# Edge-feature Gram matrix for the batch norm accumulated during the edge-slot pass instead of the node pass

A Trainium2 kernel in raw Bass, reviewed for correctness before it was run.

## The reference

~~~python
import numpy as np
import jax
import jax.numpy as jnp
def _softmax(x, axis=-1):
    return jax.nn.softmax(x, axis=axis)
def _gelu(x):
    return jax.nn.gelu(x, approximate=True)
def _silu(x):
    return jax.nn.silu(x)
def _sigmoid(x):
    return jax.nn.sigmoid(x)
def _layernorm(x, axis=-1, eps=1e-05):
    m = jnp.mean(x, axis=axis, keepdims=True)
    v = jnp.var(x, axis=axis, keepdims=True)
    return (x - m) / jnp.sqrt(v + eps)
def _scatter_add(tgt, idx, src, axis=0):
    return tgt.at[idx].add(src)
def _segment_sum(src, seg, n):
    return jax.ops.segment_sum(src, seg, n)
kernel_name = 'mk_gnn_resnorm_d2_gnn_r32_a782fe'
def setup_inputs(seed: int=0):
    np.random.seed(seed)
    _w = jnp.asarray
    def _rec_inputs():
        import jax
        import jax.numpy as jnp
        _gk = jax.random.key(seed)
        x = -0.0008691 + 1 * jax.random.normal(jax.random.fold_in(_gk, 1), (50000, 128), jnp.float32)
        src = jax.random.randint(jax.random.fold_in(_gk, 2), (25000,), 0, 50000, jnp.int32)
        dst = jax.random.randint(jax.random.fold_in(_gk, 3), (25000,), 0, 50000, jnp.int32)
        _o = jnp.argsort(dst, stable=True)
        src = src[_o]
        dst = dst[_o]
        edge_attr_96 = 5.93493e-05 + 1.00006 * jax.random.normal(jax.random.fold_in(_gk, 12), (25000, 96), jnp.float32)
        return (x, src, dst, edge_attr_96)
    x, src, dst, edge_attr_96 = _rec_inputs()
    def _L0_gnn_setup():
        import jax, jax.numpy as jnp
        import numpy as np
        N, D, H = (10000, 128, 128)
        E = 20000
        EPS = 1e-05
        def _layer_norm(x, g, b):
            mu = jnp.mean(x, axis=-1, keepdims=True)
            var = jnp.mean((x - mu) ** 2, axis=-1, keepdims=True)
            return (x - mu) * jax.lax.rsqrt(var + EPS) * g + b
        def _scatter_mean(x_t, src, dst, n):
            msgs = x_t[src]
            agg = jax.ops.segment_sum(msgs, dst, num_segments=n)
            deg = jax.ops.segment_sum(jnp.ones_like(dst, dtype=x_t.dtype), dst, num_segments=n)
            return agg / jnp.clip(deg, 1.0)[:, None]
        key = jax.random.key(seed)
        ks = jax.random.split(key, 8)
        x = jax.random.normal(ks[0], (N, D), dtype=jnp.float32)
        edge_index = jax.random.randint(ks[1], (2, E), 0, N, dtype=jnp.int64)
        s = 1.0 / np.sqrt(H)
        W1 = jax.random.uniform(ks[2], (D, H), jnp.float32, -s, s)
        b1 = jnp.zeros((H,), jnp.float32)
        g1 = jnp.ones((H,), jnp.float32)
        be1 = jnp.zeros((H,), jnp.float32)
        W2 = jax.random.uniform(ks[3], (H, H), jnp.float32, -s, s)
        b2 = jnp.zeros((H,), jnp.float32)
        g2 = jnp.ones((H,), jnp.float32)
        be2 = jnp.zeros((H,), jnp.float32)
        Wo = jax.random.uniform(ks[4], (H, D), jnp.float32, -s, s)
        bo = jnp.zeros((D,), jnp.float32)
        return dict(subgraph_embeddings=x, edge_index=edge_index, W1=W1, b1=b1, g1=g1, be1=be1, W2=W2, b2=b2, g2=g2, be2=be2, Wo=Wo, bo=bo)
    _L0_gnn_all = _L0_gnn_setup()
    _L0_gnn_in = {k: v for k, v in _L0_gnn_all.items() if k in ('W1', 'b1', 'g1', 'be1', 'W2', 'b2', 'g2', 'be2', 'Wo', 'bo')}
    del _L0_gnn_all
    def _L1_gnn_setup():
        import jax, jax.numpy as jnp
        import numpy as np
        N_NODES = 50000
        N_EDGES = 25000
        D_NODE_IN, D_EDGE, D_GRAPH = (128, 96, 64)
        HIDDEN, D_NODE_OUT = (256, 128)
        NUM_GRAPHS = 64
        BN_EPS = 1e-05
        key = jax.random.key(seed)
        ks = jax.random.split(key, 10)
        d_in = D_NODE_IN + D_EDGE + D_GRAPH
        return {'x': jax.random.normal(ks[0], (N_NODES, D_NODE_IN), jnp.float32), 'edge_index': jax.random.randint(ks[1], (2, N_EDGES), 0, N_NODES, jnp.int64), 'edge_attr': jax.random.normal(ks[2], (N_EDGES, D_EDGE), jnp.float32), 'u': jax.random.normal(ks[3], (NUM_GRAPHS, D_GRAPH), jnp.float32), 'batch': jnp.sort(jax.random.randint(ks[4], (N_NODES,), 0, NUM_GRAPHS, jnp.int64)), 'W1': jax.random.normal(ks[5], (d_in, HIDDEN), jnp.float32) / np.sqrt(d_in), 'b1': jnp.zeros((HIDDEN,), jnp.float32), 'gamma': jnp.ones((HIDDEN,), jnp.float32), 'beta': jnp.zeros((HIDDEN,), jnp.float32), 'W2': jax.random.normal(ks[6], (HIDDEN, D_NODE_OUT), jnp.float32) / np.sqrt(HIDDEN), 'b2': jnp.zeros((D_NODE_OUT,), jnp.float32)}
    _L1_gnn_all = _L1_gnn_setup()
    _L1_gnn_in = {k: v for k, v in _L1_gnn_all.items() if k in ('u', 'W1', 'b1', 'gamma', 'beta', 'W2', 'b2')}
    del _L1_gnn_all
    return {'x': x, 'src': src, 'dst': dst, 'edge_attr_96': edge_attr_96, 'L0_gnn_W1': _L0_gnn_in['W1'], 'L0_gnn_b1': _L0_gnn_in['b1'], 'L0_gnn_g1': _L0_gnn_in['g1'], 'L0_gnn_be1': _L0_gnn_in['be1'], 'L0_gnn_W2': _L0_gnn_in['W2'], 'L0_gnn_b2': _L0_gnn_in['b2'], 'L0_gnn_g2': _L0_gnn_in['g2'], 'L0_gnn_be2': _L0_gnn_in['be2'], 'L0_gnn_Wo': _L0_gnn_in['Wo'], 'L0_gnn_bo': _L0_gnn_in['bo'], 'L1_gnn_u': _L1_gnn_in['u'], 'L1_gnn_W1': _L1_gnn_in['W1'], 'L1_gnn_b1': _L1_gnn_in['b1'], 'L1_gnn_gamma': _L1_gnn_in['gamma'], 'L1_gnn_beta': _L1_gnn_in['beta'], 'L1_gnn_W2': _L1_gnn_in['W2'], 'L1_gnn_b2': _L1_gnn_in['b2']}
def reference(x, src, dst, edge_attr_96, L0_gnn_W1, L0_gnn_b1, L0_gnn_g1, L0_gnn_be1, L0_gnn_W2, L0_gnn_b2, L0_gnn_g2, L0_gnn_be2, L0_gnn_Wo, L0_gnn_bo, L1_gnn_u, L1_gnn_W1, L1_gnn_b1, L1_gnn_gamma, L1_gnn_beta, L1_gnn_W2, L1_gnn_b2):
    import jax
    import jax.numpy as jnp
    def _L0_gnn_ref(subgraph_embeddings, edge_index, W1, b1, g1, be1, W2, b2, g2, be2, Wo, bo):
        import jax, jax.numpy as jnp
        import numpy as np
        N, D, H = (10000, 128, 128)
        E = 20000
        EPS = 1e-05
        def _layer_norm(x, g, b):
            mu = jnp.mean(x, axis=-1, keepdims=True)
            var = jnp.mean((x - mu) ** 2, axis=-1, keepdims=True)
            return (x - mu) * jax.lax.rsqrt(var + EPS) * g + b
        def _scatter_mean(x_t, src, dst, n):
            msgs = x_t[src]
            agg = jax.ops.segment_sum(msgs, dst, num_segments=n)
            deg = jax.ops.segment_sum(jnp.ones_like(dst, dtype=x_t.dtype), dst, num_segments=n)
            return agg / jnp.clip(deg, 1.0)[:, None]
        x0 = subgraph_embeddings
        n = x0.shape[0]
        src, dst = (edge_index[0], edge_index[1])
        x_t = x0 @ W1 + b1
        x_t = _scatter_mean(x_t, src, dst, n)
        x = jax.nn.relu(_layer_norm(x_t, g1, be1))
        x_t = x @ W2 + b2
        x_t = _scatter_mean(x_t, src, dst, n)
        x = jax.nn.relu(_layer_norm(x + x_t, g2, be2))
        return x @ Wo + bo + x0
    def _L1_gnn_ref(x, edge_index, edge_attr, u, batch, W1, b1, gamma, beta, W2, b2):
        import jax, jax.numpy as jnp
        import numpy as np
        N_NODES = 50000
        N_EDGES = 25000
        D_NODE_IN, D_EDGE, D_GRAPH = (128, 96, 64)
        HIDDEN, D_NODE_OUT = (256, 128)
        NUM_GRAPHS = 64
        BN_EPS = 1e-05
        col = edge_index[1]
        n = x.shape[0]
        sums = jax.ops.segment_sum(edge_attr, col, num_segments=n)
        cnt = jax.ops.segment_sum(jnp.ones((edge_attr.shape[0], 1), edge_attr.dtype), col, num_segments=n)
        e_aggr = sums / jnp.maximum(cnt, 1.0)
        h = jnp.concatenate([x, e_aggr, u[batch]], axis=1)
        h = h @ W1 + b1
        mu = jnp.mean(h, axis=0)
        var = jnp.mean((h - mu) ** 2, axis=0)
        h = (h - mu) * jax.lax.rsqrt(var + BN_EPS) * gamma + beta
        h = jax.nn.relu(h)
        return h @ W2 + b2
    edge_index = jnp.stack([src, dst])
    batch0 = jnp.zeros((50000,), jnp.int32)
    x = _layernorm(x + _L0_gnn_ref(x, edge_index, L0_gnn_W1, L0_gnn_b1, L0_gnn_g1, L0_gnn_be1, L0_gnn_W2, L0_gnn_b2, L0_gnn_g2, L0_gnn_be2, L0_gnn_Wo, L0_gnn_bo), axis=-1)
    x = _layernorm(x + _L1_gnn_ref(x, edge_index, edge_attr_96, L1_gnn_u, batch0, L1_gnn_W1, L1_gnn_b1, L1_gnn_gamma, L1_gnn_beta, L1_gnn_W2, L1_gnn_b2), axis=-1)
    return x
_drawn_inputs = setup_inputs
def setup_inputs(seed=0):
    import zlib
    import numpy as np
    out = dict(_drawn_inputs(seed))
    spreads = {'L0_gnn_b1': (0.0, 0.277),
     'L0_gnn_g1': (1.0, 0.574),
     'L0_gnn_be1': (0.0, 0.1),
     'L0_gnn_b2': (0.0, 0.581),
     'L0_gnn_g2': (1.0, 0.2),
     'L0_gnn_be2': (0.0, 0.559),
     'L0_gnn_bo': (0.0, 0.1),
     'L1_gnn_b1': (0.0, 2.0),
     'L1_gnn_gamma': (1.0, 0.2),
     'L1_gnn_beta': (0.0, 0.1),
     'L1_gnn_b2': (0.0, 0.1)}
    factors = {'L1_gnn_u': 64.0}
    for name, (base, spread) in spreads.items():
        noise = np.random.default_rng([zlib.crc32(name.encode()), seed]).standard_normal(out[name].shape)
        drawn = base * np.exp(spread * noise) if base else spread * noise
        out[name] = jnp.asarray(drawn.astype(out[name].dtype))
    for name, factor in factors.items():
        out[name] = (out[name] * factor).astype(out[name].dtype)
    return out
~~~

## The kernel before

This version passed the check below.

Parts that the change does not touch are left out, as marked.

~~~python
import concourse.bass as bass
from concourse import mybir
from contextlib import ExitStack
def wait(eng, sem, value):
    if isinstance(value, int) and value <= 0:
        return
    eng.wait_ge(sem, value)
NB = 4
def unit(n, nb=NB):
    return n, n % nb, n // nb + 1
def shift(t, d, nb=NB):
    n, b, f = t
    return n + d, (b + d) % nb, f + (b + d) // nb
def pipeline(eng, total, body, nb=NB):
    loops = total // nb
    for n in range(nb):
        body(unit(n, nb))
    with eng.Fori(1, loops - 1) as i:
        for b in range(nb):
            body((i * nb + b, b, i + 1))
    for n in range((loops - 1) * nb, total):
        body(unit(n, nb))
# ... lines 23 to 26 left out
def build_gnn(nc, x, src, dst, ea, W1, b1, g1, be1, W2, b2, g2, be2, Wo, bo,
              u, V1, c1, gamma, beta, V2, c2, out):
    f32, i32, bf16, f32r = mybir.dt.float32, mybir.dt.int32, mybir.dt.bfloat16, mybir.dt.float32r
    ALU = mybir.AluOpType
    ACT = mybir.ActivationFunctionType
    P = 128
    N, D = x.shape
    E, DE = ea.shape
    H = V1.shape[1]
    DU = u.shape[1]
    EPS = 1e-5
    TG = 4
    GE = TG * P
    GROUPS = -(-E // GE)
    EP = GROUPS * GE
    TILES = GROUPS * TG
    TQ = TILES // 2
    SKIP = 60000
    FILL_A, FILL_R = 23, 17
    NT = P * FILL_R * FILL_A
    assert N <= 1 << 16 and EP < 1 << 20
    assert NT >= N and E < EP and TILES % 2 == 0
    YW = D + DE
    BR = 5
    BLK = P * BR
    BLOCKS = N // BLK
    REST = N - BLOCKS * BLK
    UNITS = BLOCKS + 1
    assert 0 < REST <= P
    src_s = nc.dram_tensor("src_sorted", [EP], i32).ap()
    dst_s = nc.dram_tensor("dst_sorted", [EP + 2], i32).ap()
    deg_s = nc.dram_tensor("degree_by_slot", [EP], f32).ap()
    NO_EDGE = EP
    x1_slot = nc.dram_tensor("x1_by_slot", [EP + 1, D], f32).ap()
    ye_tab = nc.dram_tensor("y_e_by_node", [NT, YW], f32).ap()
# ... lines 62 to 64 left out
    with ctx:
        def sb(name, shape, dt=f32):
            return ctx.enter_context(nc.sbuf_tensor(name, shape, dt))
        def sem(name):
            return ctx.enter_context(nc.semaphore(name))
# ... lines 70 to 90 left out
        gamma_col = sb("gamma_col", [P, 2])
        beta_col = sb("beta_col", [P, 2])
        src_idx = sb("src_idx", [P, TILES], i32)
        src_col = sb("src_col", [P, TILES])
        src_neg = sb("src_neg", [P, TILES])
        x1_idx = sb("x1_idx", [P, TILES], i32)
        put_idx = sb("put_idx", [P, TILES], i32)
        dst_col = sb("dst_col", [P, TILES], i32)
        rdeg = sb("rdeg", [P, TILES])
        de2 = sb("de2", [P, TILES])
        turns = sem("turns")
        def hold(eng):
            eng.sem_inc(turns, 1)
        ye_filled = sem("ye_table_filled")
        fills = ExitStack()
        fill_ye = fills.enter_context(nc.sbuf_tensor("fill_ye", [P, FILL_R, YW], f32))
        deg = fills.enter_context(nc.sbuf_tensor("deg", [TQ, 2 * P], f32))
        x1c = fills.enter_context(nc.sbuf_tensor("x1c", [P, D], f32))
        tile_dst = fills.enter_context(nc.sbuf_tensor("tile_dst", [TQ, 2, P + 1], i32))
        diff_hi = fills.enter_context(nc.sbuf_tensor("diff_hi", [TQ, 2, P + 1], bf16))
        diff_lo = fills.enter_context(nc.sbuf_tensor("diff_lo", [TQ, 2, P + 1], bf16))
        with ExitStack() as st:
            def tb(name, shape, dt=f32):
                return st.enter_context(nc.sbuf_tensor(name, shape, dt))
            def ps(name):
                return st.enter_context(nc.psum_tensor(name, [P, 512], f32))
# ... lines 117 to 170 left out
            RT = (TQ - 1).bit_length() % 2
# ... lines 172 to 185 left out
            with nc.Block() as block:
# ... lines 187 to 210 left out
                def _(act):
# ... lines 212 to 233 left out
                    act.activation(x2t[:, :], ps_t[:, 0:D], ACT.Relu, bias=be2_col[:, :],
                                   scale=g2_col[:, :]).then_inc(c_act, 1)
                @block.tensor
                def _(pe):
# ... lines 238 to 260 left out
                def _(dve):
# ... lines 262 to 278 left out
                    step(dve.bn_aggr(mv[:, :], st6[:, :]))
                    dve.tensor_scalar(rs[:, :], mv[:, 1:2], EPS, None, ALU.add).then_inc(c_var, 1)
                    dve.memset(fill_ye[:, :, D:YW], 0.0)
                    dve.wait_ge(loaded, 16 * len(weights))
                    dve.wait_ge(c_std, 1)
                    step(dve.reciprocal(rs[:, :], rs[:, :]))
                    dve.tensor_scalar(x2n[:, :], x1c[:, :], mv[:, 0:1], rs[:, :], ALU.subtract,
                                      ALU.mult).then_inc(c_norm, 1)
                    dve.wait_ge(c_y, 1)
                    step(dve.tensor_tensor(yc[:, :], ps_y[:, 0:D], bo_bc[:, :], ALU.add))
# ... lines 289 to 293 left out
                    dve.scalar_tensor_tensor(put_f[:, :], same[:, :], float(SKIP), dst_f[:, :], ALU.mult,
                                             ALU.add).then_inc(idx_f, 1)
                    dve.wait_ge(idx_t, 1)
                    for k, t in enumerate((src_idx, dst_col, put_idx)):
# ... lines 298 to 318 left out
                    k = running_max(firstT, TQ)
                    assert k == RT
                    dve.sem_inc(carry_ok, 1)
                    dve.wait_ge(carry_t, 1)
                    step(dve.tensor_copy(first_in[:, :], ps_t[0:TQ, 2 * P:2 * P + 1]))
                    step(dve.tensor_scalar(first[1][:, :], first[0][:, :], first_in[:, :], -1.0, ALU.max,
                                           ALU.mult))
                    dve.scalar_tensor_tensor(deg[:, :], first[1][:, :], 1.0, pos[:, :], ALU.add, ALU.add
                                             ).then_inc(deg_ok, 1)
                    dve.wait_ge(deg_t, 1)
                    for j in range(2):
                        last = dve.tensor_copy(degc[:, j:TILES:2], ps_y[:, (1 + j) * P:(1 + j) * P + TQ])
                    step(last)
                    dve.reciprocal(rdeg[:, :], degc[:, :])
                    dve.scalar_tensor_tensor(de2[:, :], degc[:, :], EPS, degc[:, :], ALU.mult, ALU.mult)
        def load_rows(eng, drow, row_in, match, n, b, f):
            wait(eng, match, n - NB + 1)
            hold(eng)
            eng.dma_start(drow[b][:, :], dst_s[bass.ds(n * GE, GE + 1)].rearrange("(o n) -> o n", o=1)
                          .to_broadcast([P, GE + 1])).then_inc(row_in[b], 16)
        def matches(dve, drow, row_in, S, Q, summed, carried, match, n, b, f):
            dve.wait_ge(row_in[b], 16 * f)
            wait(dve, summed, n - NB + 1)
            for c in carried:
                wait(dve, c, TG * (n - NB + 1))
            cur = drow[b][:, 1:1 + GE].rearrange("p (t n) -> p t n", n=P)
            own = dst_col[:, bass.ds(n * TG, TG)].rearrange("p (t o) -> p t o", o=1)
            before = drow[b][:, 0:GE:P].rearrange("p (t o) -> p t o", o=1)
            dve.tensor_tensor(S[b][:, :, :], cur, own.to_broadcast([P, TG, P]), ALU.is_equal)
            dve.tensor_tensor(Q[b][:, :, :], cur, before.to_broadcast([P, TG, P]),
                              ALU.is_equal).then_inc(match, 1)
        def carry(dve, sums, Q, psum, done, parts, n, b):
# ... lines 351 to 356 left out
            return tile
        def copy_idx(act, at, idx, used, idx_copied, n, b, f):
            wait(act, used[b], 64 * (f - 1))
            act.activation(idx[b][:, :], at[:, bass.ds(n * TG, TG)], ACT.Copy).then_inc(idx_copied, 1)
        def gather(pool, table, top, idx, idx_copied, rows, gat, summed, n, b, f):
            wait(pool, summed, n - NB + 1)
# ... lines 363 to 380 left out
        with ExitStack() as st:
            def tb(name, shape, dt=f32):
                return [st.enter_context(nc.sbuf_tensor(f"{name}_a{b}", shape, dt)) for b in range(NB)]
            def ps(name):
                return [st.enter_context(nc.psum_tensor(f"{name}_a{b}", [P, 512], f32)) for b in range(2)]
# ... lines 386 to 390 left out
            S = tb("S", [P, TG, P])
            Q = tb("Q", [P, TG, P])
            G = tb("G", [TQ, 2, GE], bf16)
# ... lines 394 to 408 left out
            psV = [st.enter_context(nc.psum_tensor(f"psV_a{b}", [P, 1024], f32)) for b in range(2)]
# ... lines 410 to 432 left out
            SEARCH = 5
# ... lines 434 to 436 left out
            with nc.Block() as block:
# ... lines 438 to 477 left out
                def _(pool):
                    def get(n, b, f):
                        gather(pool, x[:, :], N - 1, idx, idx_copied, xg, gat, summed, n, b, f)
                    def affine(n, b, f):
                        pool.wait_ge(n_done, n + 1)
                        hold(pool)
                        pool.tensor_tensor(z[b][:, :, :], z[b][:, :, :], bc(g1_bc[:, :], P, TG),
                                           ALU.mult).then_inc(zg, 1)
                        pool.wait_ge(zg, n + 1)
                        hold(pool)
                        pool.tensor_tensor(z[b][:, :, :], z[b][:, :, :], bc(be1_bc[:, :], P, TG),
                                           ALU.add).then_inc(zb, 1)
                    def body(t):
                        staged(GROUPS, get, t, 3)
# ... lines 492 to 573 left out
                def _(dve):
                    dve.memset(aT[NB - 1][:, TG - 1, :], 0.0).then_inc(primed, 1)
                    dve.wait_ge(primed, 1)
                    def match_up(n, b, f):
                        matches(dve, drow, row_in, S, Q, summed, [aT_done], match, n, b, f)
                    def chain(n, b, f, between=None):
                        dve.wait_ge(match, n + 1)
                        dve.wait_ge(summed, n + 1)
# ... lines 582 to 605 left out
                    def variance(n, b, f):
                        dve.wait_ge(small, 3 * n + 2)
                        dve.tensor_tensor(var[b][:, :], mv[b][:, :, 1], de2[:, bass.ds(n * TG, TG)],
                                          ALU.add).then_inc(small, 1)
                    def rstd(n, b, f):
                        dve.wait_ge(std_done, n + 1)
                        dve.reciprocal(r[b][:, :], var[b][:, :]).then_inc(r1_done, 1)
                        dve.wait_ge(r1_done, n + 1)
                        dve.scalar_tensor_tensor(nmr[b][:, :], mv[b][:, :, 0], -1.0, r[b][:, :], ALU.mult,
                                                 ALU.mult).then_inc(r_done, 1)
                    def count(n, b, f):
                        dve.wait_ge(tiles_done, n + 1)
# ... lines 618 to 622 left out
                    def find_sums(n, b, f):
                        dve.wait_ge(le_done, n + 1)
                        dve.wait_ge(sg_done, n + 1)
                        dve.scalar_tensor_tensor(hit[b][:, :], n_le[b][:, :], 2.0, n_sg[b][:, :], ALU.mult,
                                                 ALU.add).then_inc(look, 1)
                        for h in range(2):
                            at = h * 512 + P
# ... lines 630 to 633 left out
                    def find_hits(n, b, f):
                        dve.wait_ge(look, SEARCH * n + 1)
                        dve.tensor_scalar(hit[b][:, :], hit[b][:, :], P + 0.5, None, ALU.is_ge).then_inc(look, 1)
                    def find_slots(n, b, f):
                        dve.wait_ge(look, SEARCH * n + 3)
                        dve.tensor_tensor(slots[b][:, :], slots[b][:, :], hit[b][:, :], ALU.mult
                                          ).then_inc(look, 1)
                    def find_end(n, b, f):
                        dve.wait_ge(look, SEARCH * n + 4)
                        dve.tensor_scalar(x1_idx[:, bass.ds(n * TG, TG)], slots[b][:, :], float(NO_EDGE), None,
                                          ALU.add).then_inc(look, 1)
                    def body(t):
                        chain(*t, between=lambda j: staged(GROUPS, lambda *m: stats(*m, j), t, -1))
# ... lines 647 to 664 left out
        with ExitStack() as st:
            def tb(name, shape, dt=f32):
                return [st.enter_context(nc.sbuf_tensor(f"{name}_b{b}", shape, dt)) for b in range(NB)]
            def ps(name, n=1):
                return [st.enter_context(nc.psum_tensor(f"{name}_b{b}", [P, 512], f32)) for b in range(n)]
# ... lines 670 to 676 left out
            S = tb("S", [P, TG, P])
            Q = tb("Q", [P, TG, P])
            aT = tb("aT", [P, TG, P])
            eT = tb("eT", [DE, TG, P])
            st6 = tb("st6", [P, TG, 6])
            mv = tb("mv", [P, TG, 2])
            var = tb("var", [P, TG])
            r = tb("r", [P, TG])
            nmr = tb("nmr", [P, TG])
            v = tb("v", [P, TG, D])
            n2 = tb("n2", [P, TG, D])
            x2T = tb("x2T", [P, TG, P])
            ye = tb("ye", [P, TG, YW])
            psA, psE = ps("psA", 2), ps("psE", 2)
            psZ, psT, psX, psY = ps("psZ")[0], ps("psT")[0], ps("psX")[0], ps("psY")[0]
            row_in = sems("b_dst_row_loaded")
            more_in = sems("b_edge_attr_x1_degree_loaded")
            gat = sems("b_x1_gathered")
            put = sems("b_rows_scattered")
            idx_copied = sem("b_idx_copied")
            pidx_copied = sem("b_put_idx_copied")
            match = sem("b_match_ready")
            summed = sem("b_tile_sums_ready")
# ... lines 700 to 705 left out
            std_done = sem("b_std_ready")
            r1_done = sem("b_rstd_ready")
            r_done = sem("b_rstd_and_shift_ready")
            n_done = sem("b_normed")
            nt_done = sem("b_normed_transposed")
            x2_done = sem("b_x2_ready")
            y_done = sem("b_y_product_ready")
            ye_y = sem("b_row_y_part_ready")
            ye_e = sem("b_row_edge_part_ready")
            primed = sem("b_carry_zeroed")
            WHOLE, PART = divmod(E - (GROUPS - 1) * GE, P)
            assert WHOLE > 0 and PART > 0 and GROUPS > NB
            def is_last(n):
                return isinstance(n, int) and n == GROUPS - 1
            with nc.Block() as block:
                @block.sync
                def _(sp):
                    def loads(n, b, f):
                        load_rows(sp, drow, row_in, match, n, b, f)
                        wait(sp, summed, n - NB + 1)
                        wait(sp, v_done, n - NB + 1)
                        hold(sp)
                        if is_last(n):
                            sp.dma_start(eg[b][:, 0:WHOLE, :], ea[n * GE:n * GE + WHOLE * P, :]
                                         .rearrange("(t p) c -> p t c", p=P)).then_inc(more_in[b], 16)
                            sp.dma_start(eg[b][0:PART, WHOLE, :], ea[E - PART:E, :]).then_inc(more_in[b], 16)
                        else:
                            sp.dma_start(eg[b][:, :, :], ea[bass.ds(n * GE, GE), :]
# ... lines 734 to 761 left out
                def _(pe):
                    def sums(n, b, f):
# ... lines 764 to 768 left out
                        for j in range(TG):
                            pe.matmul(psA[b % 2][:, j * P:(j + 1) * P], xg[b][:, j, :], S[b][:, j, :],
                                      start=True, stop=True)
                            last = pe.matmul(psE[b % 2][0:DE, j * P:(j + 1) * P], eg[b][:, j, :], S[b][:, j, :],
                                             start=True, stop=True)
                        last.then_inc(summed, 1)
                    def product(n, b, f):
                        pe.wait_ge(aT_done, TG * (n + 1))
                        pe.wait_ge(more_in[b], 48 * f + (16 if is_last(n) else 0))
                        wait(pe, v_done, n)
                        for j in range(TG):
                            o = psZ[:, j * D:(j + 1) * D]
                            pe.matmul(o, aT[b][:, j, :], w2[:, :], start=True, stop=False)
                            last = pe.matmul(o, degr[b][:, j * P:(j + 1) * P], b2_row[:, :], start=False,
                                             stop=True)
                        last.then_inc(z_done, 1)
                        pe.wait_ge(eT_done, TG * (n + 1))
                        wait(pe, ye_e, n)
                        for j in range(TG):
                            last = pe.transpose(psT[:, j * DE:(j + 1) * DE], eT[b][:, j, :], ident[0:DE, 0:DE])
                        last.then_inc(et_done, 1)
                    def turn(n, b, f):
                        pe.wait_ge(n_done, n + 1)
                        wait(pe, x2_done, n)
                        for j in range(TG):
                            last = pe.transpose(psX[:, j * P:(j + 1) * P], n2[b][:, j, :], ident[:, :])
                        last.then_inc(nt_done, 1)
                    def outp(n, b, f):
                        pe.wait_ge(x2_done, n + 1)
                        wait(pe, ye_y, n)
                        for j in range(TG):
                            last = pe.matmul(psY[:, j * D:(j + 1) * D], x2T[b][:, j, :], wo[:, :],
                                             start=True, stop=True)
                        last.then_inc(y_done, 1)
                    def body(t):
                        staged(GROUPS, turn, t, -2)
                        staged(GROUPS, sums, t, 1)
                        staged(GROUPS, outp, t, -2)
                        product(*t)
                    sums(*unit(0))
                    pipeline(pe, GROUPS, body)
                    for n in range(GROUPS - 2, GROUPS):
                        turn(*unit(n))
                        outp(*unit(n))
                @block.scalar
                def _(act):
                    def norm(n, b, f):
                        act.wait_ge(r_done, n + 1)
                        wait(act, nt_done, n - NB + 1)
                        for j in range(TG):
                            last = act.activation(n2[b][:, j, :], v[b][:, j, :], ACT.Identity,
                                                  bias=nmr[b][:, j:j + 1], scale=r[b][:, j:j + 1])
                        last.then_inc(n_done, 1)
                    def relu(n, b, f):
                        act.wait_ge(nt_done, n + 1)
                        act.activation(x2T[b][:, :, :].rearrange("p t n -> p (t n)"), psX[:, :], ACT.Relu,
                                       bias=be2_col[:, :], scale=g2_col[:, :]).then_inc(x2_done, 1)
                    def edge_mean(n, b, f):
                        wait(act, put[b], 64 * (f - 1))
                        act.wait_ge(et_done, n + 1)
                        for j in range(TG):
                            last = act.activation(ye[b][:, j, D:YW], psT[:, j * DE:(j + 1) * DE], ACT.Copy,
                                                  scale=rdeg[:, bass.ds(n * TG + j, 1)])
                        last.then_inc(ye_e, 1)
                    def root(n, b, f):
                        act.wait_ge(small, 3 * (n + 1))
                        act.activation(var[b][:, :], var[b][:, :], ACT.Sqrt).then_inc(std_done, 1)
                    def body(t):
                        staged(GROUPS, relu, t, -2)
                        staged(GROUPS, edge_mean, t, -1)
                        staged(GROUPS, root, t, -1)
# ... lines 840 to 849 left out
                    put_indices(*unit(GROUPS - 1))
                    edge_mean(*unit(GROUPS - 1))
                    root(*unit(GROUPS - 1))
                    norm(*unit(GROUPS - 1))
                    for n in range(GROUPS - 2, GROUPS):
                        relu(*unit(n))
                @block.vector
                def _(dve):
                    dve.memset(aT[NB - 1][:, TG - 1, :], 0.0)
                    dve.memset(eT[NB - 1][:, TG - 1, :], 0.0).then_inc(primed, 1)
                    dve.wait_ge(primed, 1)
                    def match_up(n, b, f):
                        matches(dve, drow, row_in, S, Q, summed, [aT_done, eT_done], match, n, b, f)
                    def chain(n, b, f):
                        dve.wait_ge(match, n + 1)
                        dve.wait_ge(summed, n + 1)
                        wait(dve, z_done, n - NB + 1)
                        wait(dve, et_done, n - NB + 1)
                        a = carry(dve, aT, Q, psA[b % 2], aT_done, P, n, b)
                        e = carry(dve, eT, Q, psE[b % 2], eT_done, DE, n, b)
                        for j in range(TG):
                            a(j)
                            e(j)
                    def moments(n, b, f):
# ... lines 874 to 890 left out
                        dve.wait_ge(small, 3 * n + 2)
                        dve.tensor_scalar(var[b][:, :], mv[b][:, :, 1], EPS, None, ALU.add).then_inc(small, 1)
                    def rows_y(n, b, f):
                        dve.wait_ge(y_done, n + 1)
                        wait(dve, put[b], 64 * (f - 1))
                        dve.tensor_tensor(ye[b][:, :, 0:D], psY[:, :].rearrange("p (t d) -> p t d", d=D),
                                          bc(bo_bc[:, :], P, TG), ALU.add).then_inc(ye_y, 1)
                    def rstd(n, b, f):
                        dve.wait_ge(std_done, n + 1)
                        dve.reciprocal(r[b][:, :], var[b][:, :]).then_inc(r1_done, 1)
                        dve.wait_ge(r1_done, n + 1)
                        dve.scalar_tensor_tensor(nmr[b][:, :], mv[b][:, :, 0], -1.0, r[b][:, :], ALU.mult,
                                                 ALU.mult).then_inc(r_done, 1)
                    def body(t):
                        chain(*t)
                        staged(GROUPS, moments, t, -1)
                        staged(GROUPS, rows_y, t, -2)
                        staged(GROUPS, rstd, t, -1)
                        staged(GROUPS, match_up, t, 2)
                    match_up(*unit(0))
                    match_up(*unit(1))
                    pipeline(dve, GROUPS, body)
                    moments(*unit(GROUPS - 1))
                    rstd(*unit(GROUPS - 1))
                    rows_y(*unit(GROUPS - 2))
                    rows_y(*unit(GROUPS - 1))
        fills.close()
        FW = YW + 1
        def size(n):
            return (REST, 1) if isinstance(n, int) and n == BLOCKS else (P, BR)
        def rows_of(t, n, c):
            pr, rr = size(n)
            return t[bass.ds(n * BLK, pr * rr), 0:c].rearrange("(p r) c -> p r c", r=rr)
        gx = sb("gx", [P, FW])
        ge = sb("ge", [DE, DE + 1])
        vx_hi, vx_lo = sb("vx_hi", [P, H], f32r), sb("vx_lo", [P, H], f32r)
        ve_hi, ve_lo = sb("ve_hi", [DE, H], f32r), sb("ve_lo", [DE, H], f32r)
        bn_scale = sb("bn_scale", [P, 2])
        bn_shift = sb("bn_shift", [P, 2])
        h0_r = sb("h0_r", [P, UNITS * BR])
        h0_s = sb("h0_s", [P, UNITS * BR])
        CB = 6
        with ExitStack() as st:
            def tb(name, shape, dt=f32):
                return [st.enter_context(nc.sbuf_tensor(f"{name}_c{b}", shape, dt)) for b in range(CB)]
            def t1(name, shape):
                return st.enter_context(nc.sbuf_tensor(name, shape, f32))
            xb = tb("xb", [P, BR, D])
            F = tb("F", [P, BR, FW])
            st6 = tb("st6", [P, BR, 6])
            mv = tb("mv", [P, BR, 2])
            var = tb("var", [P, BR])
            psG = st.enter_context(nc.psum_tensor("psG", [P, 512], f32))
            psH = st.enter_context(nc.psum_tensor("psH", [P, 512], f32))
            blk_in = sems("c_block_loaded", CB)
            ones_set = sem("c_ones_set")
            s_done = sem("c_sum_ready")
            small = sem("c_small_steps")
            std_done = sem("c_std_ready")
            r1_done = sem("c_rstd_ready")
            r_done = sem("c_rstd_and_shift_ready")
            n_done = sem("c_h0_ready")
            m_done = sem("c_moments_added")
            with nc.Block() as block:
                @block.sync
                def _(sp):
                    def load(n, b, f):
# ... lines 958 to 960 left out
                        sp.dma_start(xb[b][0:pr, 0:rr, :], rows_of(x, n, D)).then_inc(blk_in[b], 16)
                        sp.dma_start(F[b][0:pr, 0:rr, 0:YW], rows_of(ye_tab, n, YW)).then_inc(blk_in[b], 16)
                    pipeline(sp, UNITS, lambda t: load(*t), CB)
                @block.vector
                def _(dve):
                    for b in range(CB):
                        last = dve.memset(F[b][:, :, YW:FW], 1.0)
                    last.then_inc(ones_set, 1)
                    def add(n, b, f):
                        pr, rr = size(n)
                        dve.wait_ge(blk_in[b], 32 * f)
                        y = F[b][0:pr, 0:rr, 0:D]
                        dve.scalar_tensor_tensor(y, xb[b][0:pr, 0:rr, :], 2.0, y, ALU.mult,
                                                 ALU.add).then_inc(s_done, 1)
                    def stats(n, b, f):
                        pr, rr = size(n)
# ... lines 977 to 988 left out
                    def variance(n, b, f):
                        pr, rr = size(n)
                        dve.wait_ge(small, 3 * n + 2)
                        dve.tensor_scalar(var[b][0:pr, 0:rr], mv[b][0:pr, 0:rr, 1], EPS, None,
                                          ALU.add).then_inc(small, 1)
                    def invert(n, b, f):
                        pr, rr = size(n)
                        dve.wait_ge(std_done, n + 1)
                        dve.reciprocal(h0_r[0:pr, bass.ds(n * BR, rr)], var[b][0:pr, 0:rr]).then_inc(r1_done, 1)
                    def offset(n, b, f):
                        pr, rr = size(n)
# ... lines 1000 to 1033 left out
                @block.tensor
                def _(pe):
                    pe.wait_ge(ones_set, 1)
                    def gram(n, b, f):
                        pr, rr = size(n)
                        pe.wait_ge(n_done, n + 1)
                        for j in range(rr):
                            first = isinstance(n, int) and n == 0 and j == 0
                            end = isinstance(n, int) and n == BLOCKS
                            pe.matmul(psG[:, 0:FW], F[b][0:pr, j, 0:D], F[b][0:pr, j, :], start=first, stop=end)
                            last = pe.matmul(psH[0:DE, 0:DE + 1], F[b][0:pr, j, D:YW], F[b][0:pr, j, D:FW],
                                             start=first, stop=end)
                        last.then_inc(m_done, 1)
                    pipeline(pe, UNITS, lambda t: gram(*t), CB)
                @block.gpsimd
                def _(pool):
                    pool.wait_ge(m_done, UNITS)
            gex = t1("gex", [DE, P])
            vgx = t1("vgx", [P, H])
            vge = t1("vge", [DE, H])
            cc = t1("cc", [P, 2])
            mq = t1("mq", [P, 6])
            mu = t1("mu", [P, 2])
            bvar = t1("bvar", [P, 2])
            psT = st.enter_context(nc.psum_tensor("psT_bn", [P, 512], f32))
            psX = st.enter_context(nc.psum_tensor("psX_bn", [P, 512], f32))
            psE = st.enter_context(nc.psum_tensor("psE_bn", [P, 512], f32))
            psM = st.enter_context(nc.psum_tensor("psM_bn", [P, 512], f32))
# ... lines 1062 to 1067 left out
            with nc.Block() as block:
                @block.tensor
                def _(pe):
                    pe.wait_ge(vs, 2)
                    pe.transpose(psT[0:DE, 0:P], gx[:, D:YW], ident[:, :]).then_inc(t_done, 1)
                    pe.wait_ge(vs, 7)
                    pe.matmul(psX[:, 0:H], gx[:, 0:D], vx[:, :], start=True, stop=False)
                    pe.matmul(psX[:, 0:H], gex[:, :], ve[:, :], start=False, stop=True)
                    pe.matmul(psE[0:DE, 0:H], gx[:, D:YW], vx[:, :], start=True, stop=False)
                    pe.matmul(psE[0:DE, 0:H], ge[:, 0:DE], ve[:, :], start=False, stop=True).then_inc(vg_done, 1)
                    pe.wait_ge(pr_done, 1)
                    for k in range(2):
# ... lines 1080 to 1089 left out
                    act.activation(bvar[:, :], bvar[:, :], ACT.Sqrt).then_inc(std_done, 1)
                @block.vector
                def _(dve):
                    count = [0]
                    def step(ins):
                        count[0] += 1
                        ins.then_inc(vs, 1)
                        dve.wait_ge(vs, count[0])
                    step(dve.tensor_scalar(gx[:, :], psG[:, 0:FW], 1.0 / N, None, ALU.mult))
                    step(dve.tensor_scalar(ge[:, :], psH[0:DE, 0:DE + 1], 1.0 / N, None, ALU.mult))
                    for w, hi, lo in ((vx, vx_hi, vx_lo), (ve, ve_hi, ve_lo)):
                        step(dve.tensor_copy(hi[:, :], w[:, :]))
                        step(dve.tensor_tensor(lo[:, :], w[:, :], hi[:, :].bitcast(f32), ALU.subtract))
                    dve.wait_ge(t_done, 1)
                    step(dve.tensor_copy(gex[:, :], psT[0:DE, 0:P]))
                    dve.wait_ge(vg_done, 1)
                    dve.tensor_tensor(vgx[:, :], psX[:, 0:H], vx[:, :], ALU.mult)
                    dve.tensor_tensor(vge[:, :], psE[0:DE, 0:H], ve[:, :], ALU.mult).then_inc(pr_done, 1)
                    dve.wait_ge(q_done, 1)
                    step(dve.tensor_copy(mq[:, :], psM[:, 0:6]))
                    step(dve.tensor_tensor(bvar[:, :], mq[:, 2:4], mq[:, 2:4], ALU.mult))
                    step(dve.tensor_tensor(bvar[:, :], mq[:, 0:2], bvar[:, :], ALU.subtract))
                    step(dve.tensor_scalar(bvar[:, :], bvar[:, :], EPS, None, ALU.add))
# ... lines 1113 to 1120 left out
        with ExitStack() as st:
            def tb(name, shape, n=NB, dt=f32):
                return [st.enter_context(nc.sbuf_tensor(f"{name}_d{b}", shape, dt)) for b in range(n)]
            xb = tb("xb", [P, BR, D])
            F = tb("F", [P, BR, YW])
# ... lines 1126 to 1136 left out
            psT = st.enter_context(nc.psum_tensor("psT_d", [P, 1024], f32))
            psE = st.enter_context(nc.psum_tensor("psE_d", [P, 1024], f32))
            psH = [st.enter_context(nc.psum_tensor(f"psH_d{k}", [P, 512], f32)) for k in range(2)]
            psO = st.enter_context(nc.psum_tensor("psO_d", [P, 1024], f32))
# ... lines 1141 to 1164 left out
            with nc.Block() as block:
                @block.sync
                def _(sp):
                    def load(n, b, f):
# ... lines 1169 to 1173 left out
                        sp.dma_start(xb[b][0:pr, 0:rr, :], rows_of(x, n, D)).then_inc(blk_in[b], 16)
                        sp.dma_start(F[b][0:pr, 0:rr, :], rows_of(ye_tab, n, YW)).then_inc(blk_in[b], 16)
                    pipeline(sp, UNITS, lambda t: load(*t))
                @block.gpsimd
                def _(pool):
                    def plus_b2(n, b, f):
# ... lines 1180 to 1182 left out
                        pool.tensor_tensor(hb[b][0:pr, 0:rr, :], F[b][0:pr, 0:rr, 0:D], bc(c2_bc[0:pr, :], pr, rr),
                                           ALU.add).then_inc(hb_done, 1)
                    pipeline(pool, UNITS, lambda t: plus_b2(*t))
                @block.tensor
# ... lines 1187 to 1230 left out
                def _(act):
# ... lines 1232 to 1242 left out
                    def upper(n, b, f):
                        pr, rr = size(n)
                        act.wait_ge(tr_done, n + 1)
                        wait(act, h_done, 4 * (n - 1))
                        act.activation(hT_hi[b % 2][:, 0:pr * rr], psT[:, 0:pr * rr], ACT.Copy).then_inc(hi_h, 1)
                        act.activation(eT_hi[b % 2][:, 0:pr * rr], psE[0:DE, 0:pr * rr], ACT.Copy
                                       ).then_inc(hi_e, 1)
# ... lines 1250 to 1272 left out
                def _(dve):
                    def prepare(n, b, f):
# ... lines 1275 to 1277 left out
                        dve.scalar_tensor_tensor(y, xb[b][0:pr, 0:rr, :], 2.0, y, ALU.mult,
                                                 ALU.add).then_inc(s_done, 1)
                        dve.wait_ge(s_done, n + 1)
                        for j in range(rr):
# ... lines 1282 to 1295 left out
                    def moments(n, b, f):
# ... lines 1297 to 1300 left out
                        dve.tensor_tensor(v[b][0:pr, 0:rr, :],
                                          psO[0:pr, 0:rr * D].rearrange("p (r d) -> p r d", d=D),
                                          hb[b][0:pr, 0:rr, :], ALU.add).then_inc(v_done, 1)
                        dve.wait_ge(v_done, n + 1)
                        for j in range(rr):
# ... lines 1306 to 1313 left out
                        dve.tensor_scalar(var[b][0:pr, 0:rr], mv[b][0:pr, 0:rr, 1], EPS, None,
                                          ALU.add).then_inc(small, 1)
                    def rstd(n, b, f):
                        pr, rr = size(n)
                        dve.wait_ge(std_done, n + 1)
                        dve.reciprocal(r[b][0:pr, 0:rr], var[b][0:pr, 0:rr]).then_inc(r1_done, 1)
                        dve.wait_ge(r1_done, n + 1)
                        dve.scalar_tensor_tensor(nmr[b][0:pr, 0:rr], mv[b][0:pr, 0:rr, 0], -1.0,
                                                 r[b][0:pr, 0:rr], ALU.mult, ALU.mult).then_inc(r_done, 1)
                    def body(t):
                        staged(UNITS, moments, t, -1)
# ... lines 1325 to 1333 left out
_NAMES = ['x', 'src', 'dst', 'edge_attr_96', 'L0_gnn_W1', 'L0_gnn_b1', 'L0_gnn_g1', 'L0_gnn_be1', 'L0_gnn_W2',
          'L0_gnn_b2', 'L0_gnn_g2', 'L0_gnn_be2', 'L0_gnn_Wo', 'L0_gnn_bo', 'L1_gnn_u', 'L1_gnn_W1', 'L1_gnn_b1',
          'L1_gnn_gamma', 'L1_gnn_beta', 'L1_gnn_W2', 'L1_gnn_b2']
def kernel(**inputs):
# ... lines 1338 to 1343 left out
    for name in _NAMES:
        a = _np.ascontiguousarray(inputs[name])
        arrays[f"in_{name}"] = a
        args.append(nc.dram_tensor(f"in_{name}", a.shape, _mybir.dt.from_np(a.dtype), kind="ExternalInput").ap())
    shape = arrays["in_x"].shape
    args.append(nc.dram_tensor("out_0", shape, _mybir.dt.float32, kind="ExternalOutput").ap())
# ... lines 1350 to 1353 left out
~~~

## The change

The batch-norm statistics need the second moments and the sum of the per-node edge means. The old code formed them in the node pass, with matmuls over all 50000 rows into `psH`. The new code forms them in the second edge pass, where each group of 512 slots already holds its edge means. A copy `em`, scaled by `rdeg_last`, is zero except at the last slot of each node; it is multiplied with `ye` and with a column of ones into spare columns of the `psT` bank. The vector engine adds each group's result into `e_gram`, which replaces `psH` when `ge` is formed.

~~~diff
--- before.py
+++ after.py
@@ -96,8 +96,10 @@
         x1_idx = sb("x1_idx", [P, TILES], i32)
         put_idx = sb("put_idx", [P, TILES], i32)
         dst_col = sb("dst_col", [P, TILES], i32)
         rdeg = sb("rdeg", [P, TILES])
+        rdeg_last = sb("rdeg_last", [P, TILES])
+        e_gram = sb("e_gram", [DE, DE + 1])
         de2 = sb("de2", [P, TILES])
         turns = sem("turns")
         def hold(eng):
             eng.sem_inc(turns, 1)
@@ -328,9 +330,11 @@
                     dve.wait_ge(deg_t, 1)
                     for j in range(2):
                         last = dve.tensor_copy(degc[:, j:TILES:2], ps_y[:, (1 + j) * P:(1 + j) * P + TQ])
                     step(last)
-                    dve.reciprocal(rdeg[:, :], degc[:, :])
+                    step(dve.reciprocal(rdeg[:, :], degc[:, :]))
+                    dve.scalar_tensor_tensor(rdeg_last[:, :], put_idx[:, :], N - 0.5, rdeg[:, :], ALU.is_lt,
+                                             ALU.mult)
                     dve.scalar_tensor_tensor(de2[:, :], degc[:, :], EPS, degc[:, :], ALU.mult, ALU.mult)
         def load_rows(eng, drow, row_in, match, n, b, f):
             wait(eng, match, n - NB + 1)
             hold(eng)
@@ -686,8 +690,9 @@
             v = tb("v", [P, TG, D])
             n2 = tb("n2", [P, TG, D])
             x2T = tb("x2T", [P, TG, P])
             ye = tb("ye", [P, TG, YW])
+            em = tb("em", [P, TG, DE])
             psA, psE = ps("psA", 2), ps("psE", 2)
             psZ, psT, psX, psY = ps("psZ")[0], ps("psT")[0], ps("psX")[0], ps("psY")[0]
             row_in = sems("b_dst_row_loaded")
             more_in = sems("b_edge_attr_x1_degree_loaded")
@@ -711,11 +716,13 @@
             x2_done = sem("b_x2_ready")
             y_done = sem("b_y_product_ready")
             ye_y = sem("b_row_y_part_ready")
             ye_e = sem("b_row_edge_part_ready")
+            gram_done = sem("b_edge_moments_ready")
+            gram_added = sem("b_edge_moments_added")
             primed = sem("b_carry_zeroed")
             WHOLE, PART = divmod(E - (GROUPS - 1) * GE, P)
-            assert WHOLE > 0 and PART > 0 and GROUPS > NB
+            assert WHOLE > 0 and PART > 0 and GROUPS > NB and (TG + 1) * DE < 512
             def is_last(n):
                 return isinstance(n, int) and n == GROUPS - 1
             with nc.Block() as block:
                 @block.sync
@@ -781,13 +788,25 @@
                             pe.matmul(o, aT[b][:, j, :], w2[:, :], start=True, stop=False)
                             last = pe.matmul(o, degr[b][:, j * P:(j + 1) * P], b2_row[:, :], start=False,
                                              stop=True)
                         last.then_inc(z_done, 1)
+                    def edges(n, b, f):
                         pe.wait_ge(eT_done, TG * (n + 1))
                         wait(pe, ye_e, n)
                         for j in range(TG):
                             last = pe.transpose(psT[:, j * DE:(j + 1) * DE], eT[b][:, j, :], ident[0:DE, 0:DE])
                         last.then_inc(et_done, 1)
+                    def gram(n, b, f):
+                        pe.wait_ge(ye_e, n + 1)
+                        wait(pe, gram_added, n)
+                        at = TG * DE
+                        for j in range(TG):
+                            pe.matmul(psT[0:DE, at:at + DE], em[b][:, j, :], ye[b][:, j, D:YW],
+                                      start=(j == 0), stop=(j == TG - 1))
+                        for j in range(TG):
+                            last = pe.matmul(psT[0:DE, at + DE:at + DE + 1], em[b][:, j, :], ones[:, :],
+                                             start=(j == 0), stop=(j == TG - 1))
+                        last.then_inc(gram_done, 1)
                     def turn(n, b, f):
                         pe.wait_ge(n_done, n + 1)
                         wait(pe, x2_done, n)
                         for j in range(TG):
@@ -804,10 +823,13 @@
                         staged(GROUPS, turn, t, -2)
                         staged(GROUPS, sums, t, 1)
                         staged(GROUPS, outp, t, -2)
                         product(*t)
+                        staged(GROUPS, gram, t, -1)
+                        edges(*t)
                     sums(*unit(0))
                     pipeline(pe, GROUPS, body)
+                    gram(*unit(GROUPS - 1))
                     for n in range(GROUPS - 2, GROUPS):
                         turn(*unit(n))
                         outp(*unit(n))
                 @block.scalar
@@ -825,9 +847,12 @@
                                        bias=be2_col[:, :], scale=g2_col[:, :]).then_inc(x2_done, 1)
                     def edge_mean(n, b, f):
                         wait(act, put[b], 64 * (f - 1))
                         act.wait_ge(et_done, n + 1)
-                        for j in range(TG):
+                        wait(act, gram_done, n - NB + 1)
+                        for j in range(TG):
+                            act.activation(em[b][:, j, :], psT[:, j * DE:(j + 1) * DE], ACT.Copy,
+                                           scale=rdeg_last[:, bass.ds(n * TG + j, 1)])
                             last = act.activation(ye[b][:, j, D:YW], psT[:, j * DE:(j + 1) * DE], ACT.Copy,
                                                   scale=rdeg[:, bass.ds(n * TG + j, 1)])
                         last.then_inc(ye_e, 1)
                     def root(n, b, f):
@@ -855,8 +880,9 @@
                         relu(*unit(n))
                 @block.vector
                 def _(dve):
                     dve.memset(aT[NB - 1][:, TG - 1, :], 0.0)
+                    dve.memset(e_gram[:, :], 0.0)
                     dve.memset(eT[NB - 1][:, TG - 1, :], 0.0).then_inc(primed, 1)
                     dve.wait_ge(primed, 1)
                     def match_up(n, b, f):
                         matches(dve, drow, row_in, S, Q, summed, [aT_done, eT_done], match, n, b, f)
@@ -905,16 +931,24 @@
                         chain(*t)
                         staged(GROUPS, moments, t, -1)
                         staged(GROUPS, rows_y, t, -2)
                         staged(GROUPS, rstd, t, -1)
+                        staged(GROUPS, add_moments, t, -2)
                         staged(GROUPS, match_up, t, 2)
+                    def add_moments(n, b, f):
+                        dve.wait_ge(gram_done, n + 1)
+                        wait(dve, gram_added, n)
+                        dve.tensor_tensor(e_gram[:, :], psT[0:DE, TG * DE:TG * DE + DE + 1], e_gram[:, :],
+                                          ALU.add).then_inc(gram_added, 1)
                     match_up(*unit(0))
                     match_up(*unit(1))
                     pipeline(dve, GROUPS, body)
                     moments(*unit(GROUPS - 1))
                     rstd(*unit(GROUPS - 1))
                     rows_y(*unit(GROUPS - 2))
                     rows_y(*unit(GROUPS - 1))
+                    for n in range(GROUPS - 2, GROUPS):
+                        add_moments(*unit(n))
         fills.close()
         FW = YW + 1
         def size(n):
             return (REST, 1) if isinstance(n, int) and n == BLOCKS else (P, BR)
@@ -940,9 +974,8 @@
             st6 = tb("st6", [P, BR, 6])
             mv = tb("mv", [P, BR, 2])
             var = tb("var", [P, BR])
             psG = st.enter_context(nc.psum_tensor("psG", [P, 512], f32))
-            psH = st.enter_context(nc.psum_tensor("psH", [P, 512], f32))
             blk_in = sems("c_block_loaded", CB)
             ones_set = sem("c_ones_set")
             s_done = sem("c_sum_ready")
             small = sem("c_small_steps")
@@ -1039,11 +1072,10 @@
                         pe.wait_ge(n_done, n + 1)
                         for j in range(rr):
                             first = isinstance(n, int) and n == 0 and j == 0
                             end = isinstance(n, int) and n == BLOCKS
-                            pe.matmul(psG[:, 0:FW], F[b][0:pr, j, 0:D], F[b][0:pr, j, :], start=first, stop=end)
-                            last = pe.matmul(psH[0:DE, 0:DE + 1], F[b][0:pr, j, D:YW], F[b][0:pr, j, D:FW],
-                                             start=first, stop=end)
+                            last = pe.matmul(psG[:, 0:FW], F[b][0:pr, j, 0:D], F[b][0:pr, j, :], start=first,
+                                             stop=end)
                         last.then_inc(m_done, 1)
                     pipeline(pe, UNITS, lambda t: gram(*t), CB)
                 @block.gpsimd
                 def _(pool):
@@ -1095,9 +1127,9 @@
                         count[0] += 1
                         ins.then_inc(vs, 1)
                         dve.wait_ge(vs, count[0])
                     step(dve.tensor_scalar(gx[:, :], psG[:, 0:FW], 1.0 / N, None, ALU.mult))
-                    step(dve.tensor_scalar(ge[:, :], psH[0:DE, 0:DE + 1], 1.0 / N, None, ALU.mult))
+                    step(dve.tensor_scalar(ge[:, :], e_gram[:, :], 1.0 / N, None, ALU.mult))
                     for w, hi, lo in ((vx, vx_hi, vx_lo), (ve, ve_hi, ve_lo)):
                         step(dve.tensor_copy(hi[:, :], w[:, :]))
                         step(dve.tensor_tensor(lo[:, :], w[:, :], hi[:, :].bitcast(f32), ALU.subtract))
                     dve.wait_ge(t_done, 1)
~~~

## The check

The check is the build for the chip, then a run in the instruction-level simulator with its race detector on. The run must end, and the outputs must be finite and agree with the reference within bounds. The ways it can end:

A. it passes
B. a data race: two accesses to the same memory (SBUF, PSUM or DRAM) that nothing orders, a PSUM bank conflict among them
C. a semaphore race: a wait that different increments can meet, or an increment or clear that is not ordered with a wait and can change what the wait sees
D. deadlock or hang: instructions wait on each other for ever, whether the build finds the cycle, the simulator stops, or the run times out
E. NaN or inf turns up in an output or on the way
F. wrong values: finite, but they differ from the reference by more than the check allows
G. a read of memory that was never written or still holds another tile's data, or an access out of bounds
H. the build refuses the kernel: no space, an operand or instruction that the hardware rules do not allow, or a check of the builder such as low-precision accumulation
I. the chip stops the program with an error

## The review, before the run

Sizes: E = 25000 and GE = 512, so GROUPS = 49. The pipeline bodies run t = 0..48.

**`psT`, now shared by three engines.** The transposes fill columns 0..383 and the moments fill 384..480. The Trainium skill's PSUM page says any two engines on one bank and quadrant collide, even two reads, so disjoint columns are not enough.
- PE against ACT: `gram(n)` waits `ye_e` for n + 1, and `edges(n)` waits `ye_e` for n. Safe.
- PE against DVE: `add_moments(n)` follows `rows_y(n)`, which waits `y_done` for n + 1. On PE, `outp(n)` comes after `edges(n+1)`, so those transposes are finished. The next PE write is `gram(n+1)`, which waits `gram_added` for n + 1. Safe.
- ACT against DVE: `add_moments(n)` follows `rstd(n+1)` in the DVE body. That waits for `root(n+1)`, which ACT runs after `edge_mean(n+1)`. `edge_mean(n+2)` needs `edges(n+2)`, which is behind `gram(n+1)` and so behind `gram_added`. Safe.

**Accumulation flags.** The DE-column group finishes before the ones-column group starts. Later `start` flags and transposes clear written-bits over the bank but leave data, as the same PSUM page states. The sums remain readable.

**`em` and `ye`.** ACT rewrites buffer b only after `wait(act, gram_done, n - NB + 1)`. PE reads both after `ye_e`, whose increment sits on the last activation. Safe.

**`e_gram`.** It is zeroed before `primed`. Each add waits for the previous one through `wait(dve, gram_added, n)`. Safe.

**Values.** `rdeg_last` keeps slots with `put_idx` below N − 0.5; repeats carry SKIP = 60000. Each node therefore counts once, and nodes without edges contribute zero as before. `step` now orders `rdeg` before its reader.

**Space.** `em` adds 6 KiB per partition over four buffers; 481 columns fit in a bank; no PSUM bank is added. The definition of `ones` is out of view and must be `[P, 1]`.

**Steady-state counts.** In PE body t, `gram(t-1)` waits `gram_added` ≥ t − 1, supplied by `add_moments(t-2)` in DVE body t. That sits behind `rows_y(t-2)`, which needs `outp(t-2)`. In the PE body `staged(GROUPS, outp, t, -2)` precedes `gram`, so the loop makes progress.

**The tail is the least trustworthy place, because its order differs from the body.** After t = 48, PE has run `outp` through 46 and `gram` through 47, so `y_done` can reach 47. DVE has run `rows_y` and `add_moments` through 46, so `gram_added` can reach 47.
- PE next runs `gram(*unit(GROUPS - 1))`, that is `gram(48)`. Its `wait(pe, gram_added, n)` asks for 48.
- The 48th increment is `add_moments(47)`. DVE places it in the final `for n in range(GROUPS - 2, GROUPS)`, after `rows_y(*unit(GROUPS - 2))` and `rows_y(*unit(GROUPS - 1))`.
- `rows_y(47)` waits `y_done` ≥ 48. That increment comes from `outp(47)`, which PE runs only after `gram(48)`.

PE waits for DVE's add and DVE waits for PE's product. Each engine runs its stream in order, and no other instruction increments either semaphore. `wait` skips only values at or below zero, so 48 is a real wait. `staged` at −2 cannot cover group 47 within 49 trips, as the existing `rows_y` tail calls confirm. This cycle closes whatever the timing.

A working tail would run `add_moments(47)` before `rows_y(47)`, where `rstd(48)` has already ordered it behind `edge_mean(48)`. `gram(48)` could instead move below the `turn`/`outp` loop on PE.

No earlier failure was found: races on `psT` are ordered through the body, and the new operands look legal.

Chances: A 3%, B 4%, C 1%, D 88%, E 0.5%, F 1%, G 0.5%, H 2%, I 0%.

Forecast: D

## The result

The version deadlocked.

~~~text
DeadlockException: Deadlock detected!
simulate(): machine quiescent with 39 timeline(s) still parked — deadlock:
  core 0 I-3245: parked on SemWait { wait: SyncWait { sync_type: semaphore, id: 197, ant_name: Some("b_row_y_part_ready"), wait_mode: sem_ge_imm, wait_value: Some(48), wait_reg: None }, receive_overhead_ns: 8 }
  core 0 I-3961: parked on DeviceAcquire { device: Engine { engine: PE, component: WAIT_STAGE }, role: OTHER, parts: DeviceParts { mask: 65535, mode: 0 } }
  core 0 I-3961: parked on SemWait { wait: SyncWait { sync_type: semaphore, id: 200, ant_name: Some("b_edge_moments_added"), wait_mode: sem_ge_imm, wait_value: Some(48), wait_reg: None }, receive_overhead_ns: 29 }
  core 0 I-3962: parked on DeviceAcquire { device: Engine { engine: PE, component: WAIT_STAGE }, role: OTHER, parts: DeviceParts { mask: 65535, mode: 0 } }
  core 0 I-3963: parked on DeviceAcquire { device: Engine { engine: PE, component: WAIT_STAGE }, role: OTHER, parts: DeviceParts { mask: 65535, mode: 0 } }
  core 0 I-3964: parked on DeviceAcquire { device: Engine { engine: PE, component: WAIT_STAGE }, role: OTHER, parts: DeviceParts { mask: 65535, mode: 0 } }
  core 0 I-3965: parked on DeviceAcquire { device: Engine { engine: PE, component: WAIT_STAGE }, role: OTHER, parts: DeviceParts { mask: 65535, mode: 0 } }
  core 0 I-3966: parked on DeviceAcquire { device: Engine { engine: PE, component: WAIT_STAGE }, role: OTHER, parts: DeviceParts { mask: 65535, mode: 0 } }
  core 0 I-3967: parked on DeviceAcquire { device: Engine { engine: PE, component: WAIT_STAGE }, role: OTHER, parts: DeviceParts { mask: 65535, mode: 0 } }
  core 0 I-3968: parked on DeviceAcquire { device: Engine { engine: PE, component: WAIT_STAGE }, role: OTHER, parts: DeviceParts { mask: 65535, mode: 0 } }
  core 0 I-4510: parked on SemWait { wait: SyncWait { sync_type: semaphore, id: 194, ant_name: Some("b_normed_transposed"), wait_mode: sem_ge_imm, wait_value: Some(48), wait_reg: None }, receive_overhead_ns: 8 }
  core 0 I-4512: parked on DeviceAcquire { device: Engine { engine: Activation, component: WAIT_STAGE }, role: OTHER, parts: DeviceParts { mask: 65535, mode: 0 } }
  core 0 I-5399: parked on SemWait { wait: SyncWait { sync_type: semaphore, id: 196, ant_name: Some("b_y_product_ready"), wait_mode: sem_ge_imm, wait_value: Some(48), wait_reg: None }, receive_overhead_ns: 11 }
  core 0 I-5413: parked on DeviceAcquire { device: Engine { engine: Activation, component: WAIT_STAGE }, role: OTHER, parts: DeviceParts { mask: 65535, mode: 0 } }
[cut]
~~~

## The repair

A later version passed the same check. Against the failing version:

~~~diff
--- before.py
+++ after.py
@@ -938,22 +938,21 @@
                         dve.wait_ge(gram_done, n + 1)
                         wait(dve, gram_added, n)
                         dve.tensor_tensor(e_gram[:, :], psT[0:DE, TG * DE:TG * DE + DE + 1], e_gram[:, :],
                                           ALU.add).then_inc(gram_added, 1)
                     match_up(*unit(0))
                     match_up(*unit(1))
                     pipeline(dve, GROUPS, body)
                     moments(*unit(GROUPS - 1))
                     rstd(*unit(GROUPS - 1))
-                    rows_y(*unit(GROUPS - 2))
-                    rows_y(*unit(GROUPS - 1))
                     for n in range(GROUPS - 2, GROUPS):
                         add_moments(*unit(n))
+                        rows_y(*unit(n))
         fills.close()
         FW = YW + 1
         def size(n):
             return (REST, 1) if isinstance(n, int) and n == BLOCKS else (P, BR)
         def rows_of(t, n, c):
             pr, rr = size(n)
             return t[bass.ds(n * BLK, pr * rr), 0:c].rearrange("(p r) c -> p r c", r=rr)
         gx = sb("gx", [P, FW])
         ge = sb("ge", [DE, DE + 1])
~~~

## Why

The fault lies in the order of the tail calls after the pipelines, on two engines. With GROUPS = 49, each body runs for t = 0..48. A function staged at −2 covers groups 0..46, and one staged at −1 covers 0..47.

**PE, the first waiter.** In code order the PE tail is `gram(*unit(GROUPS - 1))`, then the loop that calls `turn` and `outp` for 47 and 48. The body has issued `outp` through 46, so `y_done` stands at 47 at most. `gram(48)` contains `wait(pe, gram_added, n)`, that is 48.

**DVE, the first holder.** The tail is `moments(48)`, `rstd(48)`, `rows_y(47)`, `rows_y(48)`, then `add_moments(47)` and `add_moments(48)`. The body has run `add_moments` through 46, so `gram_added` stands at 47. The 48th increment belongs to `add_moments(47)`, which comes after `rows_y(47)` in the stream.

**The cycle.** `rows_y(47)` waits for `y_done` to reach 48. That increment is on the last matmul of `outp(47)`, which lies behind `gram(48)` on PE. So PE waits for a DVE add that stands behind a DVE wait for a PE product.

The tool's list agrees. I-3961 is parked on `b_edge_moments_added` for 48, and I-5399 on `b_y_product_ready` for 48. I-4510, on `b_normed_transposed` for 48, matches ACT's `relu(47)`, whose increment comes from `turn(47)`, also behind `gram(48)`. The wait on `b_row_y_part_ready` for 48 needs `rows_y(47)`. The last two are consequences, not causes.

The steady state does not close the same loop. In a PE body `outp(t-2)` comes before `gram(t-1)`. So `rows_y(t-2)` can run, then `add_moments(t-2)`, which gives the value `gram(t-1)` wants. The PE tail reverses that order by placing `gram` before the remaining `outp` calls, while DVE keeps `rows_y` before `add_moments`.

**The repair.** It removes the two separate `rows_y` calls and puts `rows_y(*unit(n))` after `add_moments(*unit(n))` inside the last DVE loop. `add_moments(47)` needs `gram_done` at 48, which `gram(47)` gives in the last PE body, and `gram_added` at 47, which has been reached. Its increment frees `gram(48)`; then `turn(47)` and `outp(47)` run, and `rows_y(47)` gets its 48.

This is a cure: no wait is dropped or lowered. The shared `psT` bank stays ordered in the new sequence. `rstd(48)` waits for `root(48)`, which follows `edge_mean(48)` on ACT. That in turn waits for the transposes of `edges(48)` through `et_done`. So neither ACT nor PE is using the bank when `add_moments(47)` reads it.

The essential move is `add_moments(47)` before `rows_y(47)`. The order of the two calls for group 48 does not enter the cycle: of `gram_added`, `gram(48)` needs the 48th increment and not the 49th. Nothing else in the repair changes.

Placing `gram(*unit(GROUPS - 1))` below the PE `turn`/`outp` loop would also break this cycle by the same counting (not run).

The engine of I-3245 is not settled by the visible code, nor is which instruction I-5413 is, though the list shows it waiting for Activation's wait stage; the list is cut before all 39 parked timelines are shown. The failing run ended before its outputs could be compared; the repaired version, with the same moment arithmetic, passed.

## On a chip

Yes: the same cycle would hang a chip, because each engine follows its own instruction stream and no other increment can satisfy either wait. The cycle rests on the code; the Trainium skill's page on debugging hangs names an unsatisfiable set of semaphore waits as a cause of kernel hangs, and no chip run is shown.

## The review in hindsight

The review named the fault and the letter. The deciding step was to treat the tail as a separate program: `y_done` can reach 47, `gram_added` can reach 47, and both engines then ask for 48. Having passed the body's order as safe, it noticed that the tail reverses it on PE.

The repair is the review's first suggestion, `add_moments(47)` before `rows_y(47)`.

One gap is real but small. In the `psT` section the ordering of PE against DVE rests on `rows_y(n)` preceding `add_moments(n)`, and that suggestion removes this premise for the tail. The review restated only the ACT side, through `edge_mean(48)`. The PE side follows too, since `edge_mean` waits for `et_done` from `edges(48)`, but it should have been said.

## What to carry to other kernels

When a stage is added to a software pipeline across engines, count the epilogue separately from the body, because its calls are written by hand and may come in another order. For each new wait in the tail, find the increment that meets it and see what stands before that increment in its own engine's stream. If a new pair of waits adds a handshake in the opposite direction to an existing one, check, in the tail as in the loop, that the two engines do not each place their wait before the increment that the other is waiting for.
